# A change to a kernel

A Trainium2 kernel in Tile. Each change is traced through the code before it is run; then its result is given, and at the end why.

## The inputs

From the reference program:

~~~python
kernel_name = 'mk_adj_preln_d4_adj_512_44c83b'
~~~

The reference program's inputs, by name, type and shape:

~~~text
x: float32 [3327, 512]
adj: int32 [3327, 3327]
L0_gnn_W: float32 [512, 512]
L0_gnn_a_src: float32 [8, 64]
L0_gnn_a_dst: float32 [8, 64]
L1_gnn_W: float32 [512, 512]
L1_gnn_a_l: float32 [4, 128]
L1_gnn_a_r: float32 [4, 128]
L2_gnn_W: float32 [512, 512]
L2_gnn_attn: float32 [1024, 1]
L3_gnn_W: float32 [8, 512, 64]
L3_gnn_a: float32 [8, 128]
~~~

## The kernel

This version passes the check below. Parts that the changes do not touch are left out, as marked.

~~~python
import itertools
from contextlib import ExitStack
import concourse.bass as bass
import concourse.tile as tile
from concourse import mybir
from concourse.ap import dram_disjoint_views
from concourse.masks import make_identity
from concourse._compat import with_exitstack
F32 = mybir.dt.float32
U8 = mybir.dt.uint8
BF16 = mybir.dt.bfloat16
I32 = mybir.dt.int32
# ... lines 13 to 15 left out
P = 128
# ... lines 17 to 19 left out
HEADS = [8, 4, 1, 8]
SELF = [True, True, False, False]
ELU = [False, True, True, False]
BANK = 512
# ... lines 24 to 28 left out
ROW = 528
GROUP = 4
# ... lines 31 to 34 left out
def tile_gat_dense(ctx: ExitStack, tc: tile.TileContext, x, adjT, ws, avs, out):
# ... lines 36 to 38 left out
    KC = F // P
    NL = len(HEADS)
    HF = F // 2
    def rows(t):
# ... lines 43 to 45 left out
    def split(n):
        cuts = [(NT * i + n - 1) // n for i in range(n + 1)]
        return [list(range(a, b)) for a, b in zip(cuts, cuts[1:])]
# ... lines 49 to 52 left out
    wpool = ctx.enter_context(tc.tile_pool(name="wpool", bufs=1))
# ... lines 54 to 57 left out
    mpool = ctx.enter_context(tc.tile_pool(name="mpool", bufs=4))
    epool = ctx.enter_context(tc.tile_pool(name="epool", bufs=3))
    work = ctx.enter_context(tc.tile_pool(name="work", bufs=2))
    small = ctx.enter_context(tc.tile_pool(name="small", bufs=4))
    dram = ctx.enter_context(tc.tile_pool(name="dram", bufs=1, space=bass.MemoryType.DRAM))
    ps_o = ctx.enter_context(tc.tile_pool(name="ps_o", bufs=5, space=bass.MemoryType.PSUM))
    ps_t = ctx.enter_context(tc.tile_pool(name="ps_t", bufs=1, space=bass.MemoryType.PSUM))
# ... lines 65 to 71 left out
    loops_d = [dram.tile([rows(t), NT * P], U8, name=f"loops_{t}") for t in range(NT)]
    plain_d = [dram.tile([rows(t), NT * P], U8, name=f"plain_{t}") for t in range(NT)]
    x_d = [[x[t * P:t * P + rows(t), :] for t in range(NT)]]
    for l in range(1, NL):
        x_d.append([dram.tile([rows(t), F], F32, name=f"x_{l}_{t}") for t in range(NT)])
    x_d.append([out[t * P:t * P + rows(t), :] for t in range(NT)])
    def first_mask(t, blks):
        p, c0, wd = rows(t), blks[0] * P, width(blks)
# ... lines 80 to 82 left out
        m = mpool.tile([P, WMAX], U8, name="m")
# ... lines 84 to 102 left out
    def load_mask(l, t, blks):
        p, c0, wd = rows(t), blks[0] * P, width(blks)
        m = mpool.tile([P, WMAX], U8, name="m")
        nc.sync.dma_start(m[:p, :wd], (loops_d if SELF[l] else plain_d)[t][:, c0:c0 + wd])
        return m
    class Layer:
        def __init__(self, l):
            self.l, self.H, self.D = l, HEADS[l], F // HEADS[l]
# ... lines 111 to 133 left out
        def project(self, t, xt):
            l, H, D, p = self.l, self.H, self.D, rows(t)
# ... lines 136 to 141 left out
            rstd = small.tile([P, 1], F32, name="rstd")
            nc.gpsimd.tensor_tensor(rstd[:p], ve[:p], minus_half[:p], OP.pow)
            xn = work.tile([P, F], F32, name="xn")
            nc.vector.tensor_scalar(xn[:p], xt[:p], mv[:p, 0:1], rstd[:p], OP.subtract, OP.mult)
            pt = ps_t.tile([P, KC, P], F32, name="pt")
            for k in range(KC):
                nc.tensor.transpose(pt[:, k, :p], xn[:p, k * P:(k + 1) * P], ident[:p, :p])
            hT = work.tile([P, KC, P], F32, name="hT")
            nc.scalar.activation(hT[:, :, :p], pt[:, :, :p], AF.Relu)
# ... lines 151 to 174 left out
        def targets(self, tiles):
            H = self.H
            n = len(tiles) * H
            flat = work.tile([P, P], F32, name="flat")
            nc.gpsimd.tensor_copy(flat[:, :n].rearrange("p (t h) -> p t h", h=H),
                                  self.ab[:, tiles[0]:tiles[-1] + 1, 0, :H])
            pt = ps_t.tile([P, KC, P], F32, name="pt")
            nc.tensor.transpose(pt[:n, 0, :], flat[:, :n], ident)
            aTs = work.tile([P, P], F32, name="aTs")
            nc.vector.tensor_copy(aTs[:n], pt[:n, 0, :])
            nc.sync.dma_start(self.aT[tiles[0] * H:tiles[0] * H + n, :], aTs[:n])
# ... lines 186 to 211 left out
    def attend(L, blks, heads, per_bank, xs, us, mean, first):
# ... lines 213 to 216 left out
        slots = [every[i:i + per_bank] for i in range(0, len(every), per_bank)]
        po = [ps_o.tile([P, BANK], F32, name="po") for _ in slots]
        where = {hb: (o, i * DV) for o, s in zip(po, slots) for i, hb in enumerate(s)}
# ... lines 220 to 223 left out
        for t in range(NT):
            p = rows(t)
            m = first_mask(t, blks) if first else load_mask(l, t, blks)
            for h, arow in zip(heads, arows):
# ... lines 228 to 231 left out
                if acc is not None:
# ... lines 233 to 245 left out
        if acc is not None:
# ... lines 247 to 250 left out
        for o, slot in zip(po, slots):
            n = len(slot)
            if den1 is not None:
# ... lines 254 to 260 left out
            else:
                for i, (h, b) in enumerate(slot):
                    if h == 0:
                        nc.vector.tensor_scalar(us[b][:rows(b)], den[:rows(b), i:i + 1], 0.0, None, OP.is_equal)
                nc.vector.tensor_scalar_max(rden[:, :n], den, TINY)
                nc.vector.reciprocal(rden[:, :n], rden[:, :n])
            for i, (h, b) in enumerate(slot):
                r = rows(b)
                xc = xs[b][:r, h * D:(h + 1) * D]
                num = o[:r, i * DV:i * DV + D]
                if ELU[l]:
# ... lines 272 to 280 left out
    def load_x(l, t):
        xt = xpool.tile([P, F], F32, name="xt")
        nc.sync.dma_start(xt[:rows(t)], x_d[l][t])
        return xt
    L = Layer(0)
    for tiles in CHUNKS[0]:
        for t in tiles:
            L.project(t, load_x(0, t))
        L.targets(tiles)
    for l in range(NL):
# ... lines 291 to 296 left out
        for ci, blks in enumerate(CHUNKS[l]):
# ... lines 298 to 300 left out
                attend(L, blks, range(h0, h0 + group), per_bank, xs, us, mean, l == 0 and h0 == 0)
            for b in blks:
                r = rows(b)
                if not SELF[l] and not ELU[l]:
                    nc.vector.scalar_tensor_tensor(xs[b][:r], mean[:r], us[b][:r], xs[b][:r], OP.mult, OP.add)
                nc.scalar.dma_start(x_d[l + 1][b], xs[b][:r])
                if nxt is not None and (b < EARLY or b in CHUNKS[l][-1]):
                    nxt.project(b, xs[b])
            if nxt is not None and (blks[-1] < EARLY or blks is CHUNKS[l][-1]):
                nxt.targets(blks)
            elif nxt is not None:
                late.append(blks)
        for blks in late:
            for b in blks:
                if b >= EARLY:
                    nxt.project(b, load_x(l + 1, b))
            nxt.targets(blks)
        L = nxt
def twice(ap, gap):
    return bass.AP(tensor=ap.tensor, offset=ap.offset,
                   ap=[list(ap.ap[0]), [gap, 2], list(ap.ap[-1])])
class Weights:
    def __init__(self, nc, pool, work, l, ws, avs):
        F = ws[l].shape[0]
        HF, KC = F // 2, F // P
        self.l, self.H, self.D = l, HEADS[l], F // HEADS[l]
        self.nc, self.work, self.HF = nc, work, HF
        self.w = pool.tile([P, KC, 2, HF + 8], F32, name="w")
        self.av = pool.tile([P, 2, F], F32, name="av", bufs=1)
        for s in range(2):
            nc.sync.dma_start(self.w[:, :, s, :HF],
                              ws[l][:, s * HF:(s + 1) * HF].rearrange("(k p) n -> p k n", p=P))
            nc.sync.dma_start(self.av[:, s, :], bass.AP(tensor=avs[l].tensor, offset=avs[l].offset + s * F,
                                                        ap=[[0, P], [1, F]]))
        if self.H < 8:
            nc.vector.memset(self.w[:, :, :, HF + self.H:], 0.0)
        self.left = [(s, k) for s in range(2) for k in range(KC)]
    def fold(self):
        if not self.left:
            return
        nc, HF = self.nc, self.HF
        s, k = self.left.pop(0)
        prod = self.work.tile([P, 2 * HF], F32, name="prod", bufs=1)
        nc.vector.tensor_mul(prod.rearrange("p (s n) -> p s n", s=2), self.w[:, k, :, :HF],
                             self.av[:, s, :].rearrange("p (s n) -> p s n", s=2))
        nc.vector.tensor_reduce(self.w[:, k, s, HF:HF + self.H],
                                prod.rearrange("p (h d) -> p h d", d=self.D), AX.X, OP.add)
def centred(nc, xt, small, work):
    st = small.tile([P, nc.vector.BN_STATS_DIM], F32, name="st")
    nc.vector.bn_stats(st, xt)
    mv = small.tile([P, nc.vector.BN_AGGR_DIM], F32, name="mv")
    nc.vector.bn_aggr(mv, st)
    xn = work.tile([P, xt.shape[1]], F32, name="xn")
    nc.vector.tensor_scalar(xn, xt, mv[:, 0:1], None, OP.subtract)
    ve = small.tile([P, 1], F32, name="ve")
# ... lines 356 to 372 stand in the diff
def turned(nc, xn, ident, ps_t):
    KC = xn.shape[1] // P
    pt = ps_t.tile([P, KC, P], F32, name="pt")
    for k in range(KC):
        nc.tensor.transpose(pt[:, k, :], xn[:, k * P:(k + 1) * P], ident)
    return pt
def cut(nc, pt, work):
    hT = work.tile(list(pt.shape), F32, name="hT")
    nc.scalar.activation(hT, pt, AF.Relu)
    return hT
def projected(nc, W, hT, ps_v):
    KC = hT.shape[1]
    HF = KC * P // 2
    pv = ps_v.tile([P, 2, BANK], F32, name="pv")
    for s in range(2):
        for k in range(KC):
            nc.tensor.matmul(pv[:, s, :HF + 8], hT[:, k, :], W.w[:, k, s, :],
                             start=(k == 0), stop=(k == KC - 1))
    return pv
def scaled(nc, pv, rstd, work):
    v = work.tile([P, ROW], F32, name="v", bufs=3)
    nc.scalar.activation(v.rearrange("p (s n) -> p s n", s=2), pv[:, :, :ROW // 2], AF.Copy, scale=rstd)
    return v
def centred_by_scalar(nc, xt, small, work):
    F = xt.shape[1]
    waste = work.tile([P, F], F32, name="waste", bufs=1)
    nm = small.tile([P, 1], F32, name="nm")
    nc.scalar.activation(waste, xt, AF.Copy, scale=-1.0 / F, accum_out=nm)
    xn = work.tile([P, F], F32, name="xn")
    nc.scalar.activation(xn, xt, AF.Identity, bias=nm)
    squares = small.tile([P, 1], F32, name="squares")
    waste = work.tile([P, F], F32, name="waste", bufs=1)
    nc.scalar.activation(waste, xn, AF.Square, accum_out=squares)
    ve = small.tile([P, 1], F32, name="ve")
    nc.scalar.activation(ve, squares, AF.Copy, scale=1.0 / F, bias=EPS)
    return xn, ve
class Slots:
    class Part:
        def __init__(self, pool, name, blocks):
            self.blocks, c = [], 0
            for t0, t1 in blocks:
                k = CAPS[t0] if t0 >= min(DENSE) else 1
                self.blocks.append((t0, t1, k, c))
                c += (t1 - t0) * k
            self.columns = c
            self.idx = pool.tile([P, c], I32, name="idx" + name)
            self.twice = pool.tile([P, c], I32, name="twice" + name)
    def __init__(self, pool, NT):
        self.parts = [self.Part(pool, "a", [(18, NT)]), self.Part(pool, "b", [(1, 18), (0, 1)])]
    def __call__(self, t, k, twice=False, count=1):
        for p in self.parts:
            for t0, t1, n, c in p.blocks:
                if t0 <= t < t1:
                    at = c + (t - t0) * n + k
                    return (p.twice if twice else p.idx)[:, at:at + count]
@with_exitstack
def tile_gat_stack(ctx: ExitStack, tc: tile.TileContext, x, adj, adjT, ws, avs, out):
# ... lines 430 to 436 left out
    dram = ctx.enter_context(tc.tile_pool(name="dram", bufs=1, space=bass.MemoryType.DRAM))
# ... lines 438 to 443 left out
    slots = Slots(const, NT)
# ... lines 445 to 449 left out
    with ExitStack() as c1:
        once = c1.enter_context(tc.tile_pool(name="once", bufs=1))
        wpool = c1.enter_context(tc.tile_pool(name="w0", bufs=1))
        apool = c1.enter_context(tc.tile_pool(name="adj", bufs=3))
        kpool = c1.enter_context(tc.tile_pool(name="key", bufs=3))
        work = c1.enter_context(tc.tile_pool(name="work0", bufs=2))
        small = c1.enter_context(tc.tile_pool(name="small0", bufs=4))
        ps_t = c1.enter_context(tc.tile_pool(name="ps_t0", bufs=1, space=bass.MemoryType.PSUM))
# ... lines 458 to 470 left out
        held = once.tile([P, NT], F32, name="held")
# ... lines 472 to 526 left out
        def rest(t, cand):
            top = small.tile([P, KMAX], F32, name="top")
            pieces, made = [], []
            for r in range(0, KMAX, 8):
                pieces.append(lambda r=r: nc.vector.max(top[:, r:r + 8], cand))
                if r + 8 < KMAX:
                    pieces.append(lambda r=r: nc.vector.match_replace(cand, top[:, r:r + 8], cand, -1.0))
            pieces.append(lambda: counted(t, top))
            pieces.append(lambda: made.append(sorted_in(t)))
# ... lines 536 to 545 left out
        def features(t, vx, xn, ve):
            pv = projected(nc, W, cut(nc, turned(nc, xn, ident, ps_t), work), ps_v)
            rstd = rooted(nc, ve, small, half)
            nc.scalar.activation(vx[:, :ROW].rearrange("p (s n) -> p s n", s=2), pv[:, :, :ROW // 2], AF.Copy,
                                 scale=rstd)
            nc.scalar.activation(vx[:, ROW + F:].rearrange("p (s n) -> p s n", s=2), pv[:, :, ROW // 2 - 8:ROW // 2],
                                 AF.Copy, scale=rstd)
            nc.sync.dma_start(tabx[t * P:(t + 1) * P, :], vx)
        rows = [once.tile([P, 2 * ROW], F32, name=f"vx{i}") for i in range(5)]
        count, pieces, last, normed = None, [], None, None
        with tc.manual_schedule(engines={mybir.EngineType.Pool, mybir.EngineType.DVE}):
            for t in range(NT):
# ... lines 558 to 563 left out
                if t == 1:
                    W = Weights(nc, wpool, work, 0, ws, avs)
# ... lines 566 to 570 left out
                for g in range(SEGS):
                    nc.vector.max(cand[:, g * 8:(g + 1) * 8], key[:, g * SEG:(g + 1) * SEG])
                    if g == SEGS // 2 and last is not None:
                        last()
                        last = None
# ... lines 576 to 579 left out
                if t == 1:
                    while W.left:
                        W.fold()
                if t == 2:
                    own = late_constants()
                if t > 0:
                    last = then
                pieces, then = rest(t, cand)
                vx = rows[t % 5]
                xt = vx[:, ROW:ROW + F]
                nc.scalar.dma_start(xt, x[t * P:(t + 1) * P, :])
                if normed is not None:
# ... lines 592 to 594 left out
            pieces[4:4] = [last]
            for piece in [*pieces, check, then]:
                piece()
        with tc.manual_schedule(engines={mybir.EngineType.Pool, mybir.EngineType.PE,
                                         mybir.EngineType.DVE, mybir.EngineType.Activation}):
            nc.vector.tensor_tensor_scan(base[:, 1:], ones[:, :BINS], count, 0.0, OP.mult, OP.add)
            nc.vector.tensor_mul(o, o, base[:, :BINS].unsqueeze(1).to_broadcast([P, NT, BINS]))
            rank = small.tile([P, NT], F32, name="rank", bufs=1)
            nc.vector.tensor_reduce(rank, o, AX.X, OP.add)
            nc.vector.tensor_add(rank, rank, part)
            nc.sync.dma_start(tabx[:NP, :].rearrange("(t p) c -> p t c", p=P)[:, :, F // 2:F // 2 + 1],
                              rank.unsqueeze(2))
            hi = small.tile([P, NT], F32, name="hi", bufs=1)
            nc.vector.tensor_scalar(hi, rank, 1.0 / P, -(P - 1) / 2.0 / P, OP.mult, OP.add)
            nc.vector.tensor_scalar(hi, hi, ROUND, -ROUND, OP.add, OP.add)
            lo = small.tile([P, NT], F32, name="lo", bufs=1)
            nc.vector.scalar_tensor_tensor(lo, hi, -float(P), rank, OP.mult, OP.add)
            junk = small.tile([P, BINS], F32, name="junk")
            nc.vector.tensor_tensor(junk, base[:, :BINS], limit, OP.is_gt)
            nc.vector.tensor_reduce(wrong[:, 2:3], junk, AX.X, OP.add)
            pn = ps_n.tile([P, BANK], F32, name="pn", bufs=1)
            nc.tensor.matmul(pn[0:1, :3], ones[:, 0:1], wrong, start=True, stop=True)
            worst = small.tile([1, 1], F32, name="worst", bufs=1)
            nc.vector.tensor_reduce(worst, pn[0:1, :3], AX.X, OP.max)
            nc.vector.tensor_copy(bad, worst)
            for i, part_ in enumerate(slots.parts):
                t0, t1 = min(b[0] for b in part_.blocks), max(b[1] for b in part_.blocks)
                high = fixed[:, 304:512] if i == 0 else ps_k.tile([P, BANK], F32, name="high")
                high = high[:, :NT * (t1 - t0)].rearrange("p (t h) -> p t h", h=t1 - t0)
                nc.vector.tensor_tensor(high, ahead[:, t0:t1].unsqueeze(1).to_broadcast([P, NT, t1 - t0]),
                                        hi.unsqueeze(2).to_broadcast([P, NT, t1 - t0]), OP.is_equal)
                n = part_.columns
                if i == 0:
                    (_, _, k, _), = part_.blocks
                    every = once.tile([P, NT, n], F32, name="every")
                    nc.vector.tensor_tensor(every.rearrange("p t (h k) -> p t h k", k=k),
                                            L[:, :, :k].unsqueeze(2).to_broadcast([P, NT, t1 - t0, k]),
                                            high.unsqueeze(3).to_broadcast([P, NT, t1 - t0, k]), OP.mult)
                pi = ps_i.tile([P, BANK], F32, name="pi")
                for t in range(NT):
                    if i == 0:
                        rhs = every[:, t, :]
                        nc.vector.tensor_scalar(low[:, t, :], ahead, lo[:, t:t + 1], None, OP.is_equal)
                    else:
                        rhs = spare[:, t % 2, :]
                        for b0, b1, k, c in part_.blocks:
                            nc.vector.tensor_tensor(
                                rhs[:, c:c + (b1 - b0) * k].rearrange("p (t k) -> p t k", k=k),
                                L[:, t, :k].unsqueeze(1).to_broadcast([P, b1 - b0, k]),
                                high[:, t, b0 - t0:b1 - t0].unsqueeze(2).to_broadcast([P, b1 - b0, k]), OP.mult)
                    nc.tensor.matmul(pi[:, :n], low[:, t, :], rhs, start=(t == 0), stop=(t == NT - 1))
                nc.scalar.activation(part_.idx, pi[:, :n], AF.Copy)
                nc.scalar.activation(part_.twice, pi[:, :n], AF.Copy, scale=2.0)
    with tc.If(nc.values_load(bad[0:1, 0:1]) > 0) as cond:
        tile_gat_dense(tc, x[:N, :], adjT, ws, avs, out)
    with cond.Else():
        tile_gat_lists(tc, x, adj, ws, avs, out, ident, half, slots, L, low, spare, tabx, tabs)
@with_exitstack
def tile_gat_lists(ctx: ExitStack, tc: tile.TileContext, x, adj, ws, avs, out, ident, half, slots, L, low, spare, tabx, tabs):
    nc = tc.nc
# ... lines 655 to 661 stand in the diff
    small = ctx.enter_context(tc.tile_pool(name="small", bufs=4))
    dram = ctx.enter_context(tc.tile_pool(name="dram", bufs=1, space=bass.MemoryType.DRAM))
    before = ctx.enter_context(ExitStack())
    wpool = before.enter_context(tc.tile_pool(name="wpool", bufs=2))
    work = before.enter_context(tc.tile_pool(name="work", bufs=2))
    ps_v = before.enter_context(tc.tile_pool(name="ps_v", bufs=1, space=bass.MemoryType.PSUM))
    xs = [xpool.tile([P, F], F32, name=f"x{t}") for t in range(NT)]
    wide = 3 * P
    found = dram.tile([NP, ND * P // 4], I32, name="found")
    masks = dram.tile([ND // 3, NT, P, wide // 4], I32, name="masks")
    ident_b = spool.tile([P, P], BF16, name="ident_b", bufs=1)
    nc.scalar.activation(ident_b, ident, AF.Copy)
    one, zero = [spool.tile([P, 1], F32, name=n, bufs=1) for n in ("one", "zero")]
    nc.vector.memset(one, 1.0)
    nc.vector.memset(zero, 0.0)
    L, low, spare = [t.rearrange("p a b -> p (a b)") for t in (L, low, spare)]
    def gather(out_, table, which):
        nc.gpsimd.indirect_dma_start(out=out_, out_offset=None, in_=table,
                                     in_offset=bass.IndirectOffsetOnAxis(ap=which, axis=0))
    waiting = []
    def scatter():
        while waiting:
            dst, t, rows = waiting.pop(0)
            nc.gpsimd.indirect_dma_start(out=dst, out_offset=bass.IndirectOffsetOnAxis(ap=slots(t, 0), axis=0),
                                         in_=rows, in_offset=None)
    class Tile:
        def __init__(self, l, t, W):
            self.l, self.t, self.W = l, t, W
            first = GROUP - 1 if l == 0 else GROUP
            self.k0 = [0] + list(range(first, CAPS[t], GROUP))
            self.own = first - 1 if l == 0 else 0
            self.groups = []
        def fetch(self):
            l, t = self.l, self.t
            i = len(self.groups)
            k0 = self.k0[i]
            n = (self.k0 + [CAPS[t]])[i + 1] - k0
            g = gpool.tile([P, GROUP, ROW], F32, name="g")
            for q in range(n):
                if l > 0 and k0 + q == 0:
                    nc.sync.dma_start(g[:, 0, :], tabs[l % 2][t * P:(t + 1) * P, :])
                elif l > 0:
                    gather(g[:, q, :], tabs[l % 2], slots(t, k0 + q))
                elif k0 + q == self.own:
                    gather(g[:, q:q + 2, :].rearrange("p q n -> p (q n)"), tabx, slots(t, 0))
                else:
                    gather(g[:, q, :], tabx.rearrange("r (s n) -> (r s) n", s=2),
                           slots(t, k0 + q + (k0 == 0), twice=True))
            self.groups.append((k0, n, g))
        def scored(self, i):
            H = HEADS[self.l]
            t = self.t
            k0, n, g = self.groups[i]
            if i == 0:
                self.po = pools["o"].tile([P, BANK], F32, name="bank")
# ... lines 717 to 724 left out
            nc.scalar.activation(self.wt[:, k0:k0 + n, :H], z, AF.Exp)
            if self.l == 0:
                ranks = n - (i == 0)
                nc.scalar.activation(slots(t, max(k0, 1), count=ranks), g[:, :ranks, F // 2], AF.Copy)
                if i == 0:
                    nc.scalar.activation(xs[self.t], g[:, n, :F], AF.Copy)
        def group(self, i):
            H, K, wt = HEADS[self.l], CAPS[self.t], self.wt
            D = F // H
            k0, n, g = self.groups[i]
            if H == 1:
                for q in range(n):
                    v = g[:, q, :].rearrange("p (s m) -> p s m", s=2)[:, :, :F // 2]
                    acc = self.po.rearrange("p (s m) -> p s m", s=2)
                    w = wt[:, k0 + q, 0:1]
                    if k0 + q == 0:
# ... lines 741 to 744 left out
            m = pools["m"].tile([P, GROUP, F], F32, name="m")
            for q in range(n):
                v = g[:, q, :].rearrange("p (s m) -> p s m", s=2)[:, :, :F // 2]
                out_ = self.po if k0 + q == 0 else m[:, q, :]
                nc.vector.tensor_tensor(out_.rearrange("p (s h d) -> p s h d", s=2, d=D),
                                        v.rearrange("p s (h d) -> p s h d", d=D),
                                        wt[:, k0 + q, :H].rearrange("p (s h) -> p s h", s=2)
                                        .unsqueeze(3).to_broadcast([P, 2, H // 2, D]), OP.mult)
            for q in range(k0 == 0, n):
                nc.tensor.matmul(self.po, ident, m[:, q, :], start=False, stop=(k0 + q == K - 1),
                                 skip_group_check=True)
        def divisors(self):
            H, K = HEADS[self.l], CAPS[self.t]
            den = self.den = small.tile([P, 8], F32, name="den")
            nc.vector.tensor_reduce(den[:, :H], self.wt[:, :K, :H].rearrange("p k h -> p h k"), AX.X, OP.add)
            nc.vector.tensor_scalar_max(den[:, :H], den[:, :H], TINY)
            nc.vector.reciprocal(den[:, :H], den[:, :H])
        def means(self):
            H, den = HEADS[self.l], self.den
            if H == 1:
                self.y = next(ys)
                nc.vector.tensor_scalar(self.y, self.po, den[:, 0:1], None, OP.mult)
                return
            self.y = self.po
            y = self.y.rearrange("p (h d) -> p h d", h=H)
            nc.vector.tensor_tensor(y, y, den[:, :H].unsqueeze(2).to_broadcast([P, H, F // H]), OP.mult)
        def bent(self):
            if ELU[self.l]:
                neg = work.tile([P, F], F32, name="neg", bufs=1)
                nc.scalar.activation(neg, self.y, AF.Relu, scale=-1.0)
                self.ex = work.tile([P, F], F32, name="ex", bufs=1)
                nc.scalar.activation(self.ex, neg, AF.Exp, scale=-1.0)
        def added(self):
            y, xt = self.y, xs[self.t]
            if ELU[self.l]:
                nc.vector.scalar_tensor_tensor(y, self.ex, -1.0, y, OP.add, OP.max)
            if self.W is None:
                nc.vector.tensor_add(xt, xt, y)
                waiting.append((out_v[self.t], self.t, xt))
                return
            total = small.tile([P, 1], F32, name="total")
            nc.vector.scalar_tensor_tensor(xt, y, 1.0, xt, OP.mult, OP.add, accum_out=total)
            self.nm = small.tile([P, 1], F32, name="nm")
            nc.vector.tensor_scalar(self.nm, total, -1.0 / F, None, OP.mult)
        def centre(self):
            if self.W is not None:
                self.xn = work.tile([P, F], F32, name="xn")
                nc.scalar.activation(self.xn, xs[self.t], AF.Identity, bias=self.nm)
                waste = work.tile([P, F], BF16, name="waste", bufs=1)
                self.squares = small.tile([P, 1], F32, name="squares")
                nc.scalar.activation(waste, self.xn, AF.Square, accum_out=self.squares)
        def root(self):
            if self.W is not None:
                ve = small.tile([P, 1], F32, name="ve")
                nc.vector.tensor_scalar(ve, self.squares, 1.0 / F, EPS, OP.mult, OP.add)
                self.rstd = rooted(nc, ve, small, half if HEADS[self.l] == 1 else None)
        def turn(self):
            if self.W is not None:
                self.pt = turned(nc, self.xn, ident, pools["t"])
        def cut(self):
            if self.W is not None:
                self.hT = cut(nc, self.pt, work)
        def project(self):
            if self.W is not None:
                self.pv = projected(nc, self.W, self.hT, ps_v)
        def rows(self):
            if self.W is not None:
                v = scaled(nc, self.pv, self.rstd, work)
# ... lines 813 to 826 stand in the diff
    class Mask:
        def __init__(self, t):
            self.t, self.k0 = t, [0]
        def fetch(self):
            self.a = low.bitcast(I32)
            gather(self.a, adj, slots(self.t, 0))
        def scored(self, i):
            pass
        def group(self, i):
            self.m = pools["m"].tile([P, GROUP, F], F32, name="m").rearrange("p q n -> p (q n)").bitcast(BF16)[:, :NP]
# ... lines 837 to 843 stand in the diff
        def keep(self, c0, c1):
            def piece():
                u = L.bitcast(U8)[:, c0 * P:c1 * P]
                nc.scalar.activation(u, self.pt[:, :(c1 - c0) * P], AF.Copy)
                n = P // 4
                nc.sync.dma_start(found.rearrange("(j p) c -> p j c", p=P)[:, c0:c1, self.t * n:(self.t + 1) * n],
                                  u.bitcast(I32).rearrange("p (j c) -> p j c", c=n))
            return piece
        def finish(self, s):
            for i, c0 in enumerate(range(0, NT, 7)):
                c1 = min(c0 + 7, NT)
                later(s + 1 + i, "first", self.turn(c0, c1))
                later(s + 1 + i, "last", self.keep(c0, c1))
    class Ranked:
        def __init__(self, j):
            self.j, self.k0 = j, [0]
        def fetch(self):
            n, many = ND * P // 4, low.shape[1] // (ND * P // 4)
            i = self.j % many
            self.rows = low[:, i * n:(i + 1) * n].bitcast(I32)
            gather(self.rows, found, slots(self.j, 0))
        def scored(self, i):
            pass
        finish = scored
        def group(self, i):
            nc.sync.dma_start(masks[:, self.j, :, :].rearrange("s p c -> p s c"),
                              self.rows.rearrange("p (s c) -> p s c", c=wide // 4))
    class Whole(Tile):
        def means(self):
            self.y = low[:, self.t % 3 * F:(self.t % 3 + 1) * F]
            nc.vector.tensor_scalar(self.y, self.po, self.den, None, OP.mult)
    class Wholes:
        def __init__(self, l, W):
            self.l, self.tiles = l, [Whole(l, t, W) for t in range(ND)]
            self.s = pools["e"].tile([P, ND], F32, name="s", bufs=1)
            for t in range(ND):
                nc.sync.dma_start(self.s[:, t:t + 1], tabs[l % 2][t * P:(t + 1) * P, F // 2:F // 2 + 1])
            self.b, self.c, self.mc = [pools["e"].tile([P, NT], F32, name=n, bufs=1) for n in ("b", "c", "mc")]
            self.a = [low[:, 5 * F + p % 2 * wide:5 * F + (p % 2 + 1) * wide] for p in range(ND // 3)]
            self.v, self.e, self.mk, self.r, self.pairs, self.parts = {}, {}, {}, {}, {}, {}
        def targets(self, p):
            pa = pools["t"].tile([P, F // P, P], F32, name="pt")
            for q in range(3):
                nc.tensor.matmul(pa[:, q, :], self.s[:, 3 * p + q:3 * p + q + 1].to_broadcast([P, P]), ident,
                                 start=True, stop=True)
            nc.scalar.activation(self.a[p], pa[:, :3, :], AF.Exp, scale=1.0 - SLOPE)
        def load(self, p, j):
            v = self.v[p, j] = pools["e"].tile([P, ROW], F32, name="ve", bufs=4)
            nc.sync.dma_start(v, tabs[self.l % 2][j * P:(j + 1) * P, :])
            mk = self.mk[p, j] = pools["e"].tile([P, wide], U8, name="mk", bufs=3)
            nc.sync.dma_start(mk.bitcast(I32), masks[p, j])
        def weights(self, p, j):
            if p == ND // 3:
                return
            b, c, mc = [t[:, j:j + 1] for t in (self.b, self.c, self.mc)]
            if p == 0:
# ... lines 900 to 903 left out
            r = self.r[p, j] = pools["o"].tile([P, wide], F32, name="r")
            nc.scalar.activation(r, self.a[p], AF.Relu, scale=b, bias=mc)
        def masked(self, p, j):
            if j % 2 == 0:
                self.two = pools["e"].tile([P, 2, wide], F32, name="em", bufs=3)
# ... lines 909 to 913 left out
        def part(self, p, i):
            if (p, i) not in self.parts:
                self.parts[p, i] = pools["e"].tile([P, 3, wide], F32, name="parts", bufs=2)
# ... lines 917 to 924 left out
        def products(self, p, j):
            e, v = self.e.pop((p, j)), self.v.pop((p, j))
            for q in range(3):
                tl = self.tiles[3 * p + q]
                if j == 0:
                    tl.po = pools["w"].tile([P, BANK], F32, name="whole")
                nc.tensor.matmul(tl.po.rearrange("p (s m) -> p s m", s=2), e[:, q * P:(q + 1) * P],
                                 v.rearrange("p (s m) -> p s m", s=2)[:, :, :F // 2],
                                 start=(j == 0), stop=(j == NT - 1))
        def divisors(self, p):
            self.pd = pools["t"].tile([P, F // P, P], F32, name="pt")
            for q in range(3):
                nc.tensor.matmul(self.pd[:, 0, q:q + 1], self.a[p][:, q * P:(q + 1) * P], one, start=True, stop=True)
        def means(self, p):
            den = small.tile([P, 3], F32, name="den3")
            nc.vector.reciprocal(den, self.pd[:, 0, :3])
            for q in range(3):
                tl = self.tiles[3 * p + q]
                tl.den = den[:, q:q + 1]
                tl.means()
        def place(self, n):
            per = n // (ND // 3)
            for p in range(ND // 3):
                s0 = p * per
                later(s0 - 4 if p else -1, "first", lambda p=p: self.targets(p))
                for j in range(NT):
                    s = s0 + j * (per - 2) // NT
                    later(max(s - 3, -1), "first", lambda p=p, j=j: self.load(p, j))
                    if (p, j) == (0, 0):
                        later(-1, "scored", lambda: self.weights(0, 0))
                    later(s, "first", lambda p=p, j=j: (self.masked(p, j), self.weights(*divmod(p * NT + j + 1, NT))))
                    later(s + 1, "first", lambda p=p, j=j: self.products(p, j))
                    if j % 2:
                        i = j // 2
                        later(s + 1, "first", lambda p=p, i=i: self.paired(p, i))
                        if i % 2 or j == NT - 1:
                            later(s + 2, "last", lambda p=p, i=i: self.added(p, i))
                later(s + 3, "first", lambda p=p: self.divisors(p))
                later(s + 3, "last", lambda p=p: self.means(p))
                for q in range(3):
                    self.tiles[3 * p + q].ends(s + 3 + q)
# ... lines 966 to 973 left out
    class Several:
        def __init__(self, l, n, W):
            self.l, self.n, self.H, self.D = l, n, HEADS[l], F // HEADS[l]
            self.Q = Q = self.H // 2
            self.DV = DV = self.D + 1
            self.tiles = [Tile(l, t, W) for t in range(n)]
            room = Room(low, L, spare, *([pools["e"].tile([P, 8 * BANK], F32, name="room", bufs=1)] if n > 1 else []))
# ... lines 981 to 983 left out
            self.e = [room(Q * n * P).rearrange("p (h c) -> p h c", h=Q) for _ in range(2)]
            self.c, self.b = [room(NT * Q * 2).rearrange("p (j h) -> p j h", j=NT) for _ in range(2)]
            self.vs = [room((Q + (self.H == 8)) * DV) for _ in range(2)]
            self.v = [room(ROW // 2) for _ in range(3)]
            self.mk = [room(n * P // 4).bitcast(U8) for _ in range(3)]
# ... lines 989 to 993 left out
        def begin(self):
# ... lines 995 to 997 left out
            for q in range(self.n):
                for h0 in range(0, self.H, 4):
                    pa = pools["r"].tile([P, self.n, BANK], F32, name="r")[:, 0, :].rearrange("p (h c) -> p h c", c=P)
# ... lines 1001 to 1010 left out
        def weights(self, u):
# ... lines 1012 to 1019 left out
            r = pools["r"].tile([P, self.n, BANK], F32, name="r").rearrange("p a b -> p (a b)")
# ... lines 1021 to 1039 left out
        def products(self, u):
            Q, DV = self.Q, self.DV
            j, e, vs = u % NT, self.e[u % 2], self.vs[u % 2]
            if j == 0:
                self.po = [pools["w"].tile([P, BANK], F32, name="whole") for _ in range(0, self.n * Q, self.per)]
                for o in self.po:
                    nc.tensor.matmul(o, ident, zero.to_broadcast([P, BANK]), start=True, stop=False,
                                     skip_group_check=True)
            for q in range(self.n):
                for h in range(Q):
                    o, o0 = self.where(q, h)
                    dst, mov = o[:, o0:o0 + DV], vs[:, h * DV:(h + 1) * DV]
                    if self.H == 8:
                        dst, mov = twice(dst, self.per * DV - o0), twice(mov, (Q - h) * DV)
                    nc.tensor.matmul(dst, e[:, h, q * P:(q + 1) * P], mov, start=False, stop=(j == NT - 1),
                                     skip_group_check=True)
        def where(self, q, h):
            i = q * self.Q + h
            return self.po[i // self.per], i % self.per * self.DV
        def means(self, i):
            Q, D, DV = self.Q, self.D, self.DV
            for q, tl in enumerate(self.tiles):
                tl.y = self.y[q]
                y = tl.y[:, (1 - i) * (F // 2):(2 - i) * (F // 2)].rearrange("p (h d) -> p h d", d=D)
                h = 0
                while h < Q:
                    o, o0 = self.where(q, h)
                    n = min(Q - h, self.per - o0 // DV)
                    part = o[:, o0:o0 + n * DV].rearrange("p (h d) -> p h d", d=DV)
                    den = small.tile([P, 8], F32, name="den")
                    nc.vector.reciprocal(den[:, :n], part[:, :, D])
                    nc.vector.tensor_tensor(y[:, h:h + n, :], part[:, :, :D],
                                            den[:, :n].unsqueeze(2).to_broadcast([P, n, D]), OP.mult)
                    h += n
        def place(self, s0, s1):
            later(s0 - 1, "first", self.begin)
            for u in range(3):
                later(s0 - 1, "first", lambda u=u: self.load(u))
            later(s0 - 1, "scored", lambda: (self.weights(0), self.features(0)))
            for u in range(2 * NT):
                s = s0 + u * (s1 - s0) // (2 * NT)
                later(s, "first", lambda u=u: self.masked(u))
                later(s, "scored", lambda u=u: (self.weights(u + 1), self.features(u + 1), self.load(u + 3)))
                later(s + 1, "first", lambda u=u: self.products(u))
                if u % NT == NT - 1:
                    later(s + 1, "last", lambda u=u: self.means(u // NT))
            for q in range(self.n):
                self.tiles[q].ends(s + 1 + 2 * q)
    at = {}
    def later(s, place, piece):
        at.setdefault((s, place), []).append(piece)
    out_v = dram_disjoint_views(out, NT)
    ctx.enter_context(tc.manual_schedule(engines={mybir.EngineType.Pool, mybir.EngineType.PE,
                                                  mybir.EngineType.DVE, mybir.EngineType.Activation}))
    order = list(reversed(range(NT)))
    ys = itertools.cycle([low[:, 3 * F:4 * F], low[:, 4 * F:5 * F]])
    W = None
    following = Weights(nc, wpool, work, 1, ws, avs)
    for l in range(NL):
        W, following = following, None
        if l == NL - 1:
            before.close()
# ... lines 1102 to 1107 stand in the diff
            if l < NL - 1:
                pools.update(t=pool("ps_t", 1, **psum))
            if whole:
                pools.update(w=pool("ps_w", 3, **psum), e=pool("epool", 1))
# ... lines 1112 to 1118 stand in the diff
                    if DENSE[l] > 1:
                        pools.update(e=pool("epool", 1))
                    wholes = Several(l, DENSE[l], W)
                    pw = pools["p"].tile([P, BANK], F32, name="pw")
            if not whole:
                for _ in range(2):
                    nc.tensor.matmul(pools["o"].tile([P, BANK], F32, name="bank"), ident,
                                     zero.to_broadcast([P, BANK]), start=True, stop=True)
            if DENSE[l]:
                scores = itertools.cycle([pw[:, :BANK // 2], pw[:, BANK // 2:]])
            else:
# ... lines 1130 to 1135 stand in the diff
                steps[-8:] = [s for i, step in enumerate(steps[-8:]) for s in (step, (Ranked(i), 0))]
                steps += [(Ranked(j), 0) for j in range(8, NT)]
            if whole:
# ... lines 1139 to 1145 stand in the diff
                    for piece in at.pop((s, place), []):
                        piece()
                while fetched < min(len(steps), s + LOOK):
                    steps[fetched][0].fetch()
                    fetched += 1
                do("first")
                if s + 1 < len(steps):
                    steps[s + 1][0].scored(steps[s + 1][1])
                do("scored")
                if 0 <= s < len(steps):
                    tl, i = steps[s]
                    tl.group(i)
                    if i == len(tl.k0) - 1:
                        tl.finish(s)
                do("last")
                if s == 16 and l + 2 < NL:
                    following = Weights(nc, wpool, work, l + 2, ws, avs)
                if l == 0 and s in (0, 1, 2):
                    for _ in range(3):
                        W.fold()
                if s >= 24 and s % 4 == 0 and following is not None:
                    following.fold()
            scatter()
            assert not at
def kernel(x, adj, L0_gnn_W, L0_gnn_a_src, L0_gnn_a_dst, L1_gnn_W, L1_gnn_a_l, L1_gnn_a_r, L2_gnn_W,
           L2_gnn_attn, L3_gnn_W, L3_gnn_a):
    import numpy as np
    import concourse.bacc as bacc
    from concourse.bass_utils import run_bass_kernel_spmd
    def pair(a, b):
        return np.ascontiguousarray(np.stack([np.asarray(a).reshape(-1), np.asarray(b).reshape(-1)]))
    W0, W3 = np.asarray(L0_gnn_W), np.asarray(L3_gnn_W)
    a2, a3 = np.asarray(L2_gnn_attn), np.asarray(L3_gnn_a)
    F, d3 = W0.shape[1], W3.shape[2]
    N = np.asarray(x).shape[0]
    pad = -N % P
    lists = np.pad(np.asarray(adj), ((0, pad), (0, pad)))
    lists[N:, N:] = np.eye(pad, dtype=lists.dtype)
    arrays = {
        "x": np.pad(np.asarray(x), ((0, pad), (0, 0))),
        "adj": lists,
        "adjT": np.ascontiguousarray(np.asarray(adj).T),
        "w0": np.ascontiguousarray(W0.T),
        "w1": np.asarray(L1_gnn_W),
        "w2": np.asarray(L2_gnn_W),
        "w3": np.ascontiguousarray(W3.transpose(1, 0, 2)).reshape(F, -1),
        "a0": pair(L0_gnn_a_src, L0_gnn_a_dst),
        "a1": pair(L1_gnn_a_l, L1_gnn_a_r),
        "a2": pair(a2[:F], a2[F:]),
        "a3": pair(a3[:, :d3], a3[:, d3:]),
    }
    arrays = {f"in_{k}": np.ascontiguousarray(v) for k, v in arrays.items()}
    nc = bacc.Bacc("TRN2", target_bir_lowering=False, num_devices=1)
    aps = {k: nc.dram_tensor(k, v.shape, mybir.dt.from_np(v.dtype), kind="ExternalInput").ap()
           for k, v in arrays.items()}
# ... lines 1201 to 1206 left out
~~~

## The check

Each version is built for the chip and then run in the instruction-level simulator with its race detector on. The run must end, and the outputs must be finite and agree with the reference within bounds. A version can fail by a data race, a semaphore race, a deadlock, NaN or inf, wrong values, a read of memory that it has not written, or a refusal by the build. The simulator fills memory that was never written with NaN and refuses most reads of bytes that still belong to an earlier tile. Tile gives a tile its slot at its first write; tiles of one tag take their slots in the order in which the code first writes them, while other ready work may be reordered; a deadlock over slots is found when the kernel is built.

## Change 1, to the kernel above

~~~diff
--- before.py
+++ after.py
@@ -356,17 +356,18 @@
     nc.vector.tensor_scalar_add(ve, mv[:, 1:2], EPS)
     return xn, ve
 def rooted(nc, ve, small, half=None):
-    rstd = small.tile([P, 1], F32, name="rstd")
     if half is not None:
+        rstd = small.tile([P, 1], F32, name="root")
         nc.gpsimd.tensor_tensor(rstd, ve, half, OP.pow)
         return rstd
+    rstd = small.tile([P, 1], F32, name="rstd")
     hv = small.tile([P, 1], F32, name="hv")
     nc.vector.tensor_scalar(hv, ve, -0.5, None, OP.mult)
     nc.vector.tensor_scalar(rstd.bitcast(I32), ve.bitcast(I32), -0.5, float(0x5F3759DF), OP.mult, OP.add)
-    for _ in range(3):
+    for i in range(3):
         q = small.tile([P, 1], F32, name="q")
         nc.vector.tensor_scalar(q, rstd, rstd, hv, OP.mult, OP.mult)
-        r2 = small.tile([P, 1], F32, name="rstd")
+        r2 = small.tile([P, 1], F32, name="root" if i == 2 else "rstd")
         nc.vector.tensor_scalar(r2, q, 1.5, rstd, OP.add, OP.mult)
         rstd = r2
     return rstd
@@ -655,7 +656,7 @@
     NP, F = x.shape
     NT = NP // P
     NL = len(HEADS)
-    LOOK = 7
+    LOOK = 5
     xpool = ctx.enter_context(tc.tile_pool(name="xpool", bufs=1))
     gpool = ctx.enter_context(tc.tile_pool(name="gpool", bufs=LOOK))
     spool = ctx.enter_context(tc.tile_pool(name="spool", bufs=2))
@@ -813,14 +814,22 @@
                 nc.sync.dma_start(tabs[(self.l + 1) % 2][self.t * P:(self.t + 1) * P, :], v)
         def ends(self, s):
             b = s + 1 if ELU[self.l] else s
+            cut, project, rows = (0, 1, 2) if HEADS[self.l] == 1 else (2, 3, 6)
+            e = b + 2
+            while any(e <= b1 and a1 <= e + cut for a1, b1 in turning) or \
+                    any(e + project < b1 and a1 < e + rows for a1, b1 in projecting):
+                e += 1
+            if self.W is not None:
+                turning.append((e, e + cut))
+                projecting.append((e + project, e + rows))
             for d, place, piece in [(s + 1, "scored", self.bent), (b, "last", self.added),
                                     (b + 1, "scored", self.centre), (b + 1, "last", self.root),
-                                    (b + 2, "first", self.turn), (b + 2, "last", self.cut),
-                                    (b + 3, "last", self.project), (b + 5 - (HEADS[self.l] == 1), "scored", self.rows),
-                                    (b + 5, "last", scatter)]:
+                                    (e, "first", self.turn), (e + cut, "last", self.cut),
+                                    (e + project, "last", self.project), (e + rows, "scored", self.rows),
+                                    (e + rows + 1, "last", scatter)]:
                 later(d, place, piece)
         def finish(self, s):
-            a = s if HEADS[self.l] == 1 else s + 2
+            a = s if HEADS[self.l] == 1 else s + min(4, self.after - 1 - ELU[self.l])
             later(s, "last", self.divisors)
             later(a, "last", self.means)
             self.ends(a)
@@ -837,7 +846,7 @@
             nc.scalar.activation(self.m, self.a, AF.Copy)
         def turn(self, c0, c1):
             def piece():
-                self.pt = pools["t"].tile([P, 8 * P], BF16, name="pt")
+                self.pt = pools["t"].tile([P, 8 * P], BF16, name="pm")
                 for c in range(c0, c1):
                     nc.tensor.transpose(self.pt[:, (c - c0) * P:(c - c0 + 1) * P], self.m[:, c * P:(c + 1) * P], ident_b)
             return piece
@@ -1102,6 +1111,7 @@
         with ExitStack() as c2:
             def pool(name, bufs, **kw):
                 return c2.enter_context(tc.tile_pool(name=f"{name}{l}", bufs=bufs, **kw))
+            turning, projecting = [], []
             psum = dict(space=bass.MemoryType.PSUM)
             whole = HEADS[l] == 1
             pools = {"o": pool("ps_o", 1 if whole else 2, **psum)}
@@ -1112,7 +1122,7 @@
                 wholes = Wholes(l, W)
                 pw = L[:, :BANK]
             else:
-                pools.update(m=pool("mpool", 3))
+                pools.update(m=pool("mpool", 5))
                 pools.update(p=pool("ps_p", 1 if DENSE[l] else 2, **psum))
                 if DENSE[l]:
                     pools.update(w=pool("ps_w", l // 3 + 1, **psum), r=pool("ps_r", 1, **psum))
@@ -1130,6 +1140,8 @@
                 scores = itertools.cycle([pools["p"].tile([P, BANK], F32, name="pw") for _ in range(2)])
             tiles = [Tile(l, t, W) for t in order if t >= DENSE[l]]
             steps = [(tl, i) for tl in tiles for i in range(len(tl.k0))]
+            for tl, after in zip(tiles, tiles[1:] + tiles[-1:]):
+                tl.after = len(after.k0)
             if l == 0:
                 for t in range(ND):
                     steps.insert(18 + 10 * t, (Mask(t), 0))
@@ -1139,7 +1151,7 @@
                 wholes.place(len(steps) - 8)
             elif DENSE[l]:
                 wholes.place(0, len(steps) - 8)
-            at_end = len(steps) + 12
+            at_end = len(steps) + 30
             fetched = 0
             for s in range(-1, at_end):
                 def do(place):
~~~

### Trace

1. Hunks.
   - `rooted`: the returned value moves from tag "rstd" to a new tag "root", on both the `half` path and the Newton path (`i == 2`).
   - `LOOK` 7→5: `gpool` bufs and fetch distance.
   - `ends`: turn, cut, project, rows and scatter move to steps derived from `e`, with reservation lists `turning` and `projecting`. This touches "pt", "pv", "xn", "hT", "root".
   - `finish`: `means` moves to `s + min(4, self.after - 1 - ELU)`. This touches "bank" and "den".
   - `Mask.turn`: tag "pt"→"pm", PSUM.
   - Layer loop: fresh lists per layer; `mpool` 3→5; `tl.after` set; `at_end` +12→+30.

2. Sizes. `ROW = 528` with `v` viewed as two halves of `HF + 8` gives F = 512. `high = fixed[:, 304:512]` holds 208 = NT·(NT−18), so NT = 26. `low` then has 3328 columns, which matches `5 * F + 2 * wide` = 2560 + 768.

3. SBUF. A `g` tile is 4·528·4 = 8448 bytes; two fewer free 16896. An "m" tile is 4·512·4 = 8192 bytes; two more take 16384. "root" adds four small slots, about 128 bytes after padding. Non-whole layers shrink by about 384 bytes and layer 2 shrinks by about 16 KiB. In the first phase "root" replaces "rstd" on the `half` path. No growth in total.

4. PSUM. Does "pm" fit in layer 0? `Mask.keep` fills `masks`, which the later dense code reads, so layer 0 appears to have no dense tiles; the DENSE line itself is left out. Banks: "bank" 2, "pw" 2, "pv" [P,2,512] F32 2, "pt" 2 KiB 1, "pm" 8·128·2 = 2 KiB 1. The sum is 8 of 8. Layer 2 already needs 8: "bank", "r", "pt", three "whole", two for "pv". No outer PSUM pool can therefore be open, and "pm" takes the last free bank.

5. "pm" lifetime. `finish` of a Mask places turn at (s+1+i, "first") and keep at the same step "last", for c0 = 0, 7, 14, 21. One buffer suffices, since keep i precedes turn i+1. The transposes are BF16 in and BF16 out, unit step, even count, so the PSUM write rule for 2-byte transposes in the Trainium skill leaves each element at its own address. The separate tag matters because a Tile's "pt" now lives from e "first" to e+2 "last".

6. Fetch with LOOK 5. At s = −1, steps 0..3 are fetched. At s = 0, step 4. At s, step s+4 takes the slot of s−1, whose `group` was written in the previous trip. Live `g` tiles are s..s+4, five of five. `scored(s+1)` reads a fetched tile. At the end `min(len(steps), ...)` stops it. Mask and Ranked take no `g`. `Ranked` fetches now come nearer to their step, so further behind the `keep` writes of `found`.

7. `rooted`. Newton allocations per call: "rstd", "rstd", "rstd", then "root". Every `r2` is written before it is read. Formerly the held result shared the four "rstd" slots with the other allocations of each call; now the held value sits alone in "root". Root is written at b+1 and read at b+8 when undelayed. At tile spacing 3 that keeps at most three live, of four.

8. "bank", two slots. Tile A ends at s, B at s+after, C's first `group` is s+after+1 and its `scored` s+after. A's last use is `added` at a (+1 with ELU) ≤ s+after−1, "last". Even a write in the unseen part of `scored` would come later. For after = 3 with ELU: a = s+1, b = s+2. The slot is free in time. If after were 1 with ELU, a = s−1 would never be popped, so `added` would run without its `means`; CAPS is left out. Mask steps only add distance.

9. "pt" and "pv". For 8 or 4 heads the reserved ranges are (e, e+2) inclusive for turning and (e+3, e+6) exclusive for projecting, so e values differ by at least 3. Example e = 10, e' = 13: cut A at 12 "last", turn B at 13 "first"; rows A at 16 "scored", project B at 16 "last". Both single buffers hand over in order. hT is written at e+2 and read at e+3, so two slots suffice.

10. "xn" has two slots, written at b+1 "scored" and read at e. Does delay pile up? With tile length ≥3 groups and lengths not decreasing along `order`, undelayed e values are ≥3 apart. Only the dense tile reserved first in layer 1 pushes others. Take its e0 = 50. A list tile wanting 48 gets 53; its xn is written at 47. The dense xn is written at 49 and read at 50. The next list tile wanting 51 writes xn at 50 "scored", after the dense turn, and turns at 56. The one after writes at 53 "scored", after the turn at 53 "first". Never three live. With two-group tiles the delay would grow by one per tile, until an ACT `centre` waits on a PE turn that waits on a later ACT `cut`. That rests on CAPS, unprinted.

11. Layer 2 (`cut, project, rows = 0, 1, 2`). Unconflicted times equal the old ones: turn b+2, project b+3, rows b+4. Whole tiles reserve three consecutive steps; a list tile moves at most past those. xn there: whole xns live one step each, plus one delayed list xn, so two. `Wholes.divisors` can share a step with a turn as before: `means` at "last" frees its "pt", and `cut` follows on ACT after the transposes. The printed lines show no cycle.

12. Names. `cut` inside `ends` is local; the method `cut` still finds the module function. `turning` is set before `Wholes.place` and `Several.place`, whose tiles call `ends` without needing `after`. List tiles get `after` before `finish` runs.

13. Tail. The last tile gives a ≤ len+3, b ≤ len+4, undelayed e ≤ len+6, scatter at the latest at e+7 = len+13. `at_end` = len+30 leaves 16 steps for delay. In layer 3 W is None, nothing is reserved, and a late scatter is harmless since `waiting` is drained again after the loop. Table writes end before the next layer's reads are written in program order, so Tile tracks them.

14. "den": four slots, held now up to four steps while `Several.means` also draws from the tag. Slots come from a free pool and its dens are consumed at once on the same engine. Closed.

15. Weighing. No certain fault appears. The riskiest new access is the "xn"/"pt" hold across delayed turns, closed by `while any(e <= b1 and a1 <= e + cut ...)` provided tiles span at least three groups; if not, a deadlock or the closing assert would follow. The forecast is a pass.

Verdict before the run: it passes the check (chance of passing: 75 in 100).

### Result

The version passed the check. It also gave the right result on a Trainium2 chip.

## Why change 1 passed

A near version deadlocked:

~~~text
DeadlockException: Deadlock detected!
Tile bank_34738 (needed by I-34789, InstTensorTensor from kernel.py::750) is waiting for a slot of tag 'bank' (without tag= or offset=, a tile's tag is its name) of pool 'ps_o1' (bufs=2); all of that tag's slots are held by bank_34549, bank_34641.
Tile g_34801 (needed by I-34804, InstDMACopy from kernel.py::680) is waiting for a slot of tag 'g' (without tag= or offset=, a tile's tag is its name) of pool 'gpool' (bufs=5); all of that tag's slots are held by g_34629, g_34668, g_34695, g_34732, g_34758.
If the tiles on a line above must be live at the same time, raise bufs= for their tag or give some of them another tag.
[cut]
~~~

From that version to this one:

~~~diff
--- before.py
+++ after.py
@@ -830,5 +830,5 @@
                 later(d, place, piece)
         def finish(self, s):
-            a = s if HEADS[self.l] == 1 else s + min(4, self.after)
+            a = s if HEADS[self.l] == 1 else s + min(4, self.after - 1 - ELU[self.l])
             later(s, "last", self.divisors)
             later(a, "last", self.means)
~~~

The tightest place is the two-slot "bank" tag of a layer with list tiles and ELU. Let tile A end at step s, B fill s+1 to s+after, and C make its first `group` at s+after+1. C's first `tensor_tensor` into `self.po` needs A's slot, and A's last use of it is `added`, at "last" of b = a+1. `do("last")` comes after `tl.group(i)` in a trip, and both run on the vector engine in written order, so b must be at most s+after. `min(4, self.after - 1 - ELU[self.l])` gives b ≤ s+after−1; for after = 3, a = s+1 and b = s+2. That also precedes C's `scored` at s+after.

The near version used `min(4, self.after)`. With ELU and after ≤ 4, b becomes s+after+1: C's write is issued before the `added` that would free its slot. The message shows this in `ps_o1`, layer 1, where `ELU` is True: an InstTensorTensor waits while bank_34549 and bank_34641 hold both slots. These are likely C, A and B. The full "g" tag, five slots from `LOOK`, likely follows from groups that cannot proceed.

The slot rule comes from the message and the order from the code. That after was 4 or less there is inferred, since CAPS is not printed.

The trace in hindsight. The forecast was right. Step 8 decided it: it found the bound `added` ≤ s+after−1 that the near version lacked. One detail of step 4 is false: `Mask.keep` writes `found`, and `Ranked.group` fills `masks` from it; the bank count there does not rest on that. Steps 8 and 10 rested on CAPS, which is left out. The pass shows that neither a tile with after = 1 under ELU nor a pile-up of delayed "xn" tiles stopped this build; shorter lists are not run. Step 4 inferred layer 0's lack of dense tiles with DENSE unprinted, and the build's acceptance settles that the banks fit. Step 10 took only one dense tile reserved first in layer 1; DENSE is not printed, but with "bank" 2, "pw" 1, "whole" 1, "pt" 1 and "pv" 2 the eight banks leave one for "r", which takes a bank per dense tile, so there is at most one.

To carry over. When a change postpones the last use of a double-buffered PSUM tile in a manually ordered step schedule, compute that step for the shortest following tile and check that it is written before the first write of the tile two later, counting the order of places within one trip and any extra ELU step.
